# Query bias moved out of the matmul into ScalarE activations, with the feature map, semaphores and setup scratch adjusted to match

A Trainium2 kernel in raw Bass, reviewed for correctness before it was run.

## The reference

~~~python
import numpy as np
import jax
import jax.numpy as jnp
def _softmax(x, axis=-1):
    return jax.nn.softmax(x, axis=axis)
def _gelu(x):
    return jax.nn.gelu(x, approximate=True)
def _silu(x):
    return jax.nn.silu(x)
def _sigmoid(x):
    return jax.nn.sigmoid(x)
def _layernorm(x, axis=-1, eps=1e-05):
    m = jnp.mean(x, axis=axis, keepdims=True)
    v = jnp.var(x, axis=axis, keepdims=True)
    return (x - m) / jnp.sqrt(v + eps)
def _scatter_add(tgt, idx, src, axis=0):
    return tgt.at[idx].add(src)
def _segment_sum(src, seg, n):
    return jax.ops.segment_sum(src, seg, n)
kernel_name = 'mk_hybrid_d1_jaxref_r4_bd9baf'
def setup_inputs(seed: int=0):
    np.random.seed(seed)
    _w = jnp.asarray
    def _L0_attn_a_setup():
        import jax, jax.numpy as jnp
        import numpy as np
        NUM_HEADS = 16
        D_MODEL = 256
        HEAD_DIM = D_MODEL // NUM_HEADS
        EPS = 1e-06
        def _feature_map(x):
            return jax.nn.elu(x) + 1.0
        key = jax.random.key(seed)
        ks = jax.random.split(key, 9)
        B, S, D = (4, 2048, D_MODEL)
        scale = 1.0 / np.sqrt(D)
        inputs_q = jax.random.normal(ks[0], (B, S, D), dtype=jnp.float32)
        Wq = jax.random.normal(ks[1], (D, D), dtype=jnp.float32) * scale
        Wk = jax.random.normal(ks[2], (D, D), dtype=jnp.float32) * scale
        Wv = jax.random.normal(ks[3], (D, D), dtype=jnp.float32) * scale
        Wo = jax.random.normal(ks[4], (D, D), dtype=jnp.float32) * scale
        bq = jnp.zeros((D,), jnp.float32)
        bk = jnp.zeros((D,), jnp.float32)
        bv = jnp.zeros((D,), jnp.float32)
        bo = jnp.zeros((D,), jnp.float32)
        return {'inputs_q': inputs_q, 'Wq': Wq, 'bq': bq, 'Wk': Wk, 'bk': bk, 'Wv': Wv, 'bv': bv, 'Wo': Wo, 'bo': bo}
    _L0_attn_a_in = _L0_attn_a_setup()
    def _L0_attn_b_setup():
        import jax, jax.numpy as jnp
        import numpy as np
        B, CTX, DIMS, HEAD = (8, 1024, 256, 16)
        HD = DIMS // HEAD
        EPS = 1e-05
        THRESH = 0.01
        FACTOR = 0.1
        MAX_IT = 3
        def _ln(x, w):
            m = jnp.mean(x, axis=-1, keepdims=True)
            v = jnp.mean((x - m) ** 2, axis=-1, keepdims=True)
            return (x - m) * jax.lax.rsqrt(v + EPS) * w
        key = jax.random.key(seed)
        ks = jax.random.split(key, 9)
        w = lambda k, shp: jax.random.normal(k, shp, jnp.float32) * 0.02
        return {'x': jax.random.normal(ks[0], (B, CTX, DIMS), jnp.float32), 'qw': w(ks[1], (DIMS, DIMS)), 'qb': jnp.zeros((DIMS,), jnp.float32), 'kw': w(ks[2], (DIMS, DIMS)), 'vw': w(ks[3], (DIMS, DIMS)), 'vb': jnp.zeros((DIMS,), jnp.float32), 'ow': w(ks[4], (DIMS, DIMS)), 'ob': jnp.zeros((DIMS,), jnp.float32), 'lna_w': jnp.ones((DIMS,), jnp.float32), 'lnb_w': jnp.ones((DIMS,), jnp.float32), 'lnc_w': jnp.ones((HD,), jnp.float32), 'lnd_w': jnp.ones((HD,), jnp.float32), 'lqw': w(ks[5], (HD, HD)), 'lqb': jnp.zeros((HD,), jnp.float32), 'lkw': w(ks[6], (HD, HD)), 'lkb': jnp.zeros((HD,), jnp.float32), 'lvw': w(ks[7], (HD, HD)), 'lvb': jnp.zeros((HD,), jnp.float32)}
    _L0_attn_b_in = _L0_attn_b_setup()
    def _L0_ffn_setup():
        import jax, jax.numpy as jnp
        import numpy as np
        D_MODEL = 256
        EXPERT_DIM = 128
        N_EXPERTS = 8
        TOP_K = 2
        def _sq_relu(h):
            return jnp.square(jax.nn.relu(h))
        key = jax.random.key(seed)
        ks = jax.random.split(key, 6)
        s = 0.02
        x = jax.random.normal(ks[0], (2, 512, D_MODEL), dtype=jnp.float32)
        Ws1 = jax.random.normal(ks[1], (D_MODEL, EXPERT_DIM), dtype=jnp.float32) * s
        Ws2 = jax.random.normal(ks[2], (EXPERT_DIM, D_MODEL), dtype=jnp.float32) * s
        W1 = jax.random.normal(ks[3], (N_EXPERTS, D_MODEL, EXPERT_DIM), dtype=jnp.float32) * s
        W2 = jax.random.normal(ks[4], (N_EXPERTS, EXPERT_DIM, D_MODEL), dtype=jnp.float32) * s
        Wr = jax.random.normal(ks[5], (D_MODEL, N_EXPERTS), dtype=jnp.float32) * s
        return {'x': x, 'Ws1': Ws1, 'Ws2': Ws2, 'W1': W1, 'W2': W2, 'Wr': Wr}
    _L0_ffn_in = _L0_ffn_setup()
    _d = {'L0_attn_a_inputs_q': _L0_attn_a_in['inputs_q'], 'L0_attn_a_Wq': _L0_attn_a_in['Wq'], 'L0_attn_a_bq': _L0_attn_a_in['bq'], 'L0_attn_a_Wk': _L0_attn_a_in['Wk'], 'L0_attn_a_bk': _L0_attn_a_in['bk'], 'L0_attn_a_Wv': _L0_attn_a_in['Wv'], 'L0_attn_a_bv': _L0_attn_a_in['bv'], 'L0_attn_a_Wo': _L0_attn_a_in['Wo'], 'L0_attn_a_bo': _L0_attn_a_in['bo'], 'L0_attn_b_qw': _L0_attn_b_in['qw'], 'L0_attn_b_qb': _L0_attn_b_in['qb'], 'L0_attn_b_kw': _L0_attn_b_in['kw'], 'L0_attn_b_vw': _L0_attn_b_in['vw'], 'L0_attn_b_vb': _L0_attn_b_in['vb'], 'L0_attn_b_ow': _L0_attn_b_in['ow'], 'L0_attn_b_ob': _L0_attn_b_in['ob'], 'L0_attn_b_lna_w': _L0_attn_b_in['lna_w'], 'L0_attn_b_lnb_w': _L0_attn_b_in['lnb_w'], 'L0_attn_b_lnc_w': _L0_attn_b_in['lnc_w'], 'L0_attn_b_lnd_w': _L0_attn_b_in['lnd_w'], 'L0_attn_b_lqw': _L0_attn_b_in['lqw'], 'L0_attn_b_lqb': _L0_attn_b_in['lqb'], 'L0_attn_b_lkw': _L0_attn_b_in['lkw'], 'L0_attn_b_lkb': _L0_attn_b_in['lkb'], 'L0_attn_b_lvw': _L0_attn_b_in['lvw'], 'L0_attn_b_lvb': _L0_attn_b_in['lvb'], 'L0_ffn_Ws1': _L0_ffn_in['Ws1'], 'L0_ffn_Ws2': _L0_ffn_in['Ws2'], 'L0_ffn_W1': _L0_ffn_in['W1'], 'L0_ffn_W2': _L0_ffn_in['W2'], 'L0_ffn_Wr': _L0_ffn_in['Wr']}
    _x0 = _d['L0_attn_a_inputs_q']
    _d['L0_attn_a_inputs_q'] = jax.random.normal(jax.random.fold_in(jax.random.key(seed), 1), (4, 2048, 256), dtype=_x0.dtype)
    del _x0
    return _d
def reference(L0_attn_a_inputs_q, L0_attn_a_Wq, L0_attn_a_bq, L0_attn_a_Wk, L0_attn_a_bk, L0_attn_a_Wv, L0_attn_a_bv, L0_attn_a_Wo, L0_attn_a_bo, L0_attn_b_qw, L0_attn_b_qb, L0_attn_b_kw, L0_attn_b_vw, L0_attn_b_vb, L0_attn_b_ow, L0_attn_b_ob, L0_attn_b_lna_w, L0_attn_b_lnb_w, L0_attn_b_lnc_w, L0_attn_b_lnd_w, L0_attn_b_lqw, L0_attn_b_lqb, L0_attn_b_lkw, L0_attn_b_lkb, L0_attn_b_lvw, L0_attn_b_lvb, L0_ffn_Ws1, L0_ffn_Ws2, L0_ffn_W1, L0_ffn_W2, L0_ffn_Wr):
    def _L0_attn_a_ref(inputs_q, Wq, bq, Wk, bk, Wv, bv, Wo, bo):
        import jax, jax.numpy as jnp
        import numpy as np
        NUM_HEADS = 16
        D_MODEL = 256
        HEAD_DIM = D_MODEL // NUM_HEADS
        EPS = 1e-06
        def _feature_map(x):
            return jax.nn.elu(x) + 1.0
        B, S, D = inputs_q.shape
        H, Dh = (NUM_HEADS, HEAD_DIM)
        q = (inputs_q @ Wq + bq).reshape(B, S, H, Dh)
        k = (inputs_q @ Wk + bk).reshape(B, S, H, Dh)
        v = (inputs_q @ Wv + bv).reshape(B, S, H, Dh)
        q = _feature_map(q)
        k = _feature_map(k)
        kv = jnp.einsum('bkhd,bkhm->bhdm', k, v)
        out = jnp.einsum('bqhd,bhdm->bqhm', q, kv)
        normalizer = jnp.einsum('bqhd,bkhd->bqh', q, k)
        normalizer = jnp.maximum(normalizer, EPS)
        out = out / normalizer[..., None]
        out = out.reshape(B, S, D)
        return out @ Wo + bo
    def _L0_attn_b_ref(x, qw, qb, kw, vw, vb, ow, ob, lna_w, lnb_w, lnc_w, lnd_w, lqw, lqb, lkw, lkb, lvw, lvb):
        import jax, jax.numpy as jnp
        import numpy as np
        B, CTX, DIMS, HEAD = (8, 1024, 256, 16)
        HD = DIMS // HEAD
        EPS = 1e-05
        THRESH = 0.01
        FACTOR = 0.1
        MAX_IT = 3
        def _ln(x, w):
            m = jnp.mean(x, axis=-1, keepdims=True)
            v = jnp.mean((x - m) ** 2, axis=-1, keepdims=True)
            return (x - m) * jax.lax.rsqrt(v + EPS) * w
        b, ctx, dims = x.shape
        q = _ln(x, lna_w) @ qw.T + qb
        xb = _ln(x, lnb_w)
        k = xb @ kw.T
        v = xb @ vw.T + vb
        split = lambda t: t.reshape(b, ctx, HEAD, HD).transpose(0, 2, 1, 3)
        query, key_t, value = (split(q), split(k), split(v))
        eff = min(ctx, HEAD)
        kn = _ln(key_t[:, :, :eff, :] @ lkw.T + lkb, lnd_w)
        vi = value[:, :, :eff, :] @ lvw.T + lvb
        scale = 1.0 / np.sqrt(HD)
        def step(qcur):
            qn = _ln(qcur[:, :, :eff, :] @ lqw.T + lqb, lnc_w)
            logits = jnp.einsum('bhqd,bhkd->bhqk', qn, kn) * scale
            attn = jax.nn.softmax(logits, axis=-1) @ vi
            return jnp.zeros_like(qcur).at[:, :, :eff, :].set(attn)
        prev = jnp.zeros_like(query)
        attn_out = jnp.zeros_like(query)
        qcur = query
        done = jnp.asarray(False)
        for it in range(MAX_IT):
            iter_out = step(qcur)
            diff = jnp.mean(jnp.abs(iter_out - prev))
            brk = (diff < THRESH + FACTOR * diff) & jnp.asarray(it > 0) & ~done
            attn_out = jnp.where(done, attn_out, iter_out)
            prev = jnp.where(done, prev, iter_out)
            qcur = jnp.where(done | brk, qcur, qcur + iter_out)
            done = done | brk
        out = attn_out.transpose(0, 2, 1, 3).reshape(b, ctx, dims)
        return out @ ow.T + ob
    def _L0_ffn_ref(x, Ws1, Ws2, W1, W2, Wr):
        import jax, jax.numpy as jnp
        import numpy as np
        D_MODEL = 256
        EXPERT_DIM = 128
        N_EXPERTS = 8
        TOP_K = 2
        def _sq_relu(h):
            return jnp.square(jax.nn.relu(h))
        shape = x.shape
        xf = x.reshape(-1, D_MODEL)
        out_shared = _sq_relu(xf @ Ws1) @ Ws2
        logits = xf @ Wr
        top_vals, top_idx = jax.lax.top_k(logits, TOP_K)
        rw = jax.nn.softmax(top_vals.astype(jnp.float32), axis=-1).astype(x.dtype)
        onehot = jax.nn.one_hot(top_idx, N_EXPERTS, dtype=x.dtype)
        prob = jnp.einsum('tk,tke->te', rw, onehot)
        prob = jnp.trunc(prob)
        h = _sq_relu(jnp.einsum('td,edf->tef', xf, W1))
        y = jnp.einsum('tef,efd->ted', h, W2)
        out_routed = jnp.einsum('ted,te->td', y, prob)
        return (out_shared + out_routed).reshape(shape)
    x = L0_attn_a_inputs_q
    x = x + _L0_attn_a_ref(_layernorm(x, axis=-1), L0_attn_a_Wq, L0_attn_a_bq, L0_attn_a_Wk, L0_attn_a_bk, L0_attn_a_Wv, L0_attn_a_bv, L0_attn_a_Wo, L0_attn_a_bo)
    x = x + _L0_ffn_ref(_layernorm(x, axis=-1), L0_ffn_Ws1, L0_ffn_Ws2, L0_ffn_W1, L0_ffn_W2, L0_ffn_Wr)
    x = x + _L0_attn_b_ref(_layernorm(x, axis=-1), L0_attn_b_qw, L0_attn_b_qb, L0_attn_b_kw, L0_attn_b_vw, L0_attn_b_vb, L0_attn_b_ow, L0_attn_b_ob, L0_attn_b_lna_w, L0_attn_b_lnb_w, L0_attn_b_lnc_w, L0_attn_b_lnd_w, L0_attn_b_lqw, L0_attn_b_lqb, L0_attn_b_lkw, L0_attn_b_lkb, L0_attn_b_lvw, L0_attn_b_lvb)
    x = x + _L0_ffn_ref(_layernorm(x, axis=-1), L0_ffn_Ws1, L0_ffn_Ws2, L0_ffn_W1, L0_ffn_W2, L0_ffn_Wr)
    return x
_drawn_inputs = setup_inputs
def setup_inputs(seed=0):
    import zlib
    import numpy as np
    out = dict(_drawn_inputs(seed))
    spreads = {'L0_attn_a_bq': (0.0, 0.8),
     'L0_attn_a_bk': (0.0, 0.8),
     'L0_attn_a_bv': (0.0, 0.1),
     'L0_attn_a_bo': (0.0, 0.1),
     'L0_attn_b_qb': (0.0, 0.8),
     'L0_attn_b_vb': (0.0, 0.8),
     'L0_attn_b_ob': (0.0, 0.1),
     'L0_attn_b_lna_w': (1.0, 0.6),
     'L0_attn_b_lnb_w': (1.0, 0.6),
     'L0_attn_b_lnc_w': (1.0, 0.6),
     'L0_attn_b_lnd_w': (1.0, 0.6),
     'L0_attn_b_lqb': (0.0, 0.8),
     'L0_attn_b_lkb': (0.0, 0.8),
     'L0_attn_b_lvb': (0.0, 0.8)}
    factors = {'L0_attn_a_Wq': 8.0,
     'L0_attn_a_Wk': 4.072,
     'L0_attn_b_qw': 8.0,
     'L0_attn_b_kw': 8.0,
     'L0_attn_b_vw': 8.0,
     'L0_attn_b_ow': 8.0,
     'L0_attn_b_lqw': 8.0,
     'L0_attn_b_lkw': 8.0,
     'L0_attn_b_lvw': 8.0}
    for name, (base, spread) in spreads.items():
        noise = np.random.default_rng([zlib.crc32(name.encode()), seed]).standard_normal(out[name].shape)
        drawn = base * np.exp(spread * noise) if base else spread * noise
        out[name] = jnp.asarray(drawn.astype(out[name].dtype))
    for name, factor in factors.items():
        out[name] = (out[name] * factor).astype(out[name].dtype)
    return out
~~~

## The kernel before

This version passed the check below.

Parts that the change does not touch are left out, as marked.

~~~python
from contextlib import ExitStack
import concourse.bass as bass
from concourse import mybir
F32 = mybir.dt.float32
F32R = mybir.dt.float32r
BF16 = mybir.dt.bfloat16
I32 = mybir.dt.int32
ALU = mybir.AluOpType
ACT = mybir.ActivationFunctionType
AX = mybir.AxisListType.X
P = 128
B, S, D = 4, 2048, 256
C = D // P
H, HD = 16, 16
HC = H // C
T = 4
GT = T * P
G = S // GT
NG = B * G
F = 128
NE = 8
KVW = P + HC
LN_EPS = 1e-5
NORM_EPS = 1e-6
SPT = 16
SP = B * SPT
ITERS = 3
THRESH, FACTOR = 0.01, 0.1
# ... lines 29 to 33 left out
def hybrid_kernel(nc, x_in, Wq, bq, Wk, bk, Wv, bv, Wo, bo, qw, qb, kw, vw, vb, ow, ob,
# ... lines 35 to 38 left out
    def rows(w):
        return w.rearrange("(c p) n -> p c n", p=P)
    def row(v):
        return v.rearrange("(o n) -> o n", o=1)
    with ExitStack() as ctx:
        def sb(name, shape, dt=F32):
            return ctx.enter_context(nc.sbuf_tensor(name, shape, dt))
        def ps(name):
            return ctx.enter_context(nc.psum_tensor(name, [P, 2, 512], F32))
        def sem(name):
            return ctx.enter_context(nc.semaphore(name))
        x_all = sb("x_all", [P, NG * T, D])
        q_all = sb("q_all", [P, NG * C, GT])
        kv_all = sb("kv_all", [P, B * C, KVW])
        ident = sb("ident", [P, P])
        head_mask = sb("head_mask", [P, HC])
        ones_row = sb("ones_row", [P, GT], BF16)
        bias3 = sb("bias3", [P, 2 * D], BF16)
        ob_rows = sb("ob_rows", [P, D])
        wo_hi, wo_lo = sb("wo_hi", [P, C, D], F32R), sb("wo_lo", [P, C, D], F32R)
        o_hi, o_lo = sb("o_hi", [P, C, GT], F32R), sb("o_lo", [P, C, GT], F32R)
        ws1 = sb("ws1", [P, C, F])
        ws2 = sb("ws2", [P, D])
        wr = sb("wr", [P, C, NE])
        routed_flag = sb("routed_flag", [1, 1], I32)
        wr_tmp = sb("wr_tmp", [P, C * NE])
        wr_max = sb("wr_max", [1, 4])
        ones_f = sb("ones_f", [P, P])
        minus_half = sb("minus_half", [P, H])
        minus_one = sb("minus_one", [P, 1])
# ... lines 69 to 79 left out
        SCR = 9 * 1024 + 8
        scratch = sb("scratch", [P, SCR])
        used = [0]
        def part(n):
            a = scratch[:, used[0]:used[0] + n]
            used[0] += n
            assert used[0] <= SCR
            return a
        xn = [part(T * (D + 1)).rearrange("p (t d) -> p t d", t=T) for _ in range(2)]
        k_tok = part(T * D).rearrange("p (t d) -> p t d", t=T)
        exp_kq = part(T * D)
        exp_k = exp_kq.rearrange("p (t d) -> p t d", t=T)
        exp_q = exp_kq.rearrange("p (c n) -> p c n", c=C)
        setup_start = used[0]
        wq_raw = part(C * D).rearrange("p (c n) -> p c n", c=C)
        wk_raw = part(C * D).rearrange("p (c n) -> p c n", c=C)
        bias_rows = part(2 * D)
        bpart = part(2 * D).bitcast(BF16).rearrange("p (k n) -> p k n", k=2)
        wv, wo_raw = [part(C * D).rearrange("p (c n) -> p c n", c=C) for _ in range(2)]
        bv_rows, bo_rows = part(D), part(D)
        kv_tmp = part(C * P).rearrange("p (c n) -> p c n", c=C)
        g_sb = part(C * (D + 1)).rearrange("p (c n) -> p c n", c=C)
        used[0] = 0
        o_tok = part(T * D).rearrange("p (k n) -> p k n", k=T * C)
        y2 = part(T * D).rearrange("p (t d) -> p t d", t=T)
        y3 = part(T * D).rearrange("p (t d) -> p t d", t=T)
        x2t = part(C * GT).rearrange("p (c n) -> p c n", c=C)
        used[0] = setup_start
        q_cur = [part(C * GT).rearrange("p (c n) -> p c n", c=C) for _ in range(2)]
        x3t = part(C * GT).rearrange("p (c n) -> p c n", c=C)
        h2, h3 = part(GT), part(GT)
        x_out = part(T * D).rearrange("p (t d) -> p t d", t=T)
        with ExitStack() as pass1_memory:
            def sb1(name, shape):
                return pass1_memory.enter_context(nc.sbuf_tensor(name, shape, F32R))
# ... lines 115 to 118 left out
        PT, PA, PB, PG = ps("PT"), ps("PA"), ps("PB"), ps("PG")
# ... lines 120 to 148 left out
        dsum = after_raw(8)
        out_cur = after_raw(D, SP)
        later_q = [q_all[:, (b * G + 1) * C:(b * G + 2) * C, :].rearrange("p k n -> p (k n)") for b in range(B)]
        kn_mask = [later_q[0][:, c * HC * SP:(c + 1) * HC * SP] for c in range(C)]
        lg, pr, pr_t = [piece[0:SP, :] for piece in later_q[1:]]
        last_q = [carve(q_all[:, (b * G + 2) * C:(b * G + 3) * C, :].rearrange("p k n -> p (k n)")) for b in range(2)]
        out_prev, dif, att = [last_q[0](D, SP) for _ in range(3)]
        tmpd, x_s_out = [last_q[1](D, SP) for _ in range(2)]
        h_s = last_q[1](SP)
        w_loaded = sem("w_loaded")
        w2_loaded = sem("w2_loaded")
        wr_loaded = sem("wr_loaded")
        bias_loaded = sem("bias_loaded")
        consts = sem("consts")
        pool_setup = sem("pool_setup")
        setup_dve = sem("setup_dve")
        w_split = sem("w_split")
        bias_ready = sem("bias_ready")
        wr_sq, wr_sum, flag_ready = sem("wr_sq"), sem("wr_sum"), sem("flag_ready")
        x_loaded = [sem(f"x_loaded{g}") for g in range(G)]
        bn1, stat1, pow1, rstd1, norm1 = [sem(n) for n in ("bn1", "stat1", "pow1", "rstd1", "norm1")]
        bn2, stat2, pow2, rstd2, norm2 = [sem(n) for n in ("bn2", "stat2", "pow2", "rstd2", "norm2")]
        bn3, stat3, pow3, rstd3, norm3 = [sem(n) for n in ("bn3", "stat3", "pow3", "rstd3", "norm3")]
        t1_mm, t1_hi, t1_lo = sem("t1_mm"), sem("t1_hi"), sem("t1_lo")
        k_mm, k_exp, k_done = sem("k_mm"), sem("k_exp"), sem("k_done")
        q_mm, q_exp, q_done = sem("q_mm"), sem("q_exp"), sem("q_done")
        g_mm, g_copied, gt_mm, gt_copied, kv_mm, kv_step, kv_done = [
            sem(n) for n in ("g_mm", "g_copied", "gt_mm", "gt_copied", "kv_mm", "kv_step", "kv_done")]
        q_copied, o_mm, o_max, o_inv, o_done = [sem(n) for n in ("q_copied", "o_mm", "o_max", "o_inv", "o_done")]
        ot_mm, o_hi_done, o_lo_done, w_mm, w_added = [sem(n) for n in ("ot_mm", "o_hi_done", "o_lo_done", "w_mm", "w_added")]
        t2_mm, t2_done, f1_mm, f1_relu, f1_sq, f2_mm, f2_added = [
            sem(n) for n in ("t2_mm", "t2_done", "f1_mm", "f1_relu", "f1_sq", "f2_mm", "f2_added")]
        t3_mm, t3_done, f3_mm, f3_relu, f3_sq, f4_mm, f4_added = [
            sem(n) for n in ("t3_mm", "t3_done", "f3_mm", "f3_relu", "f3_sq", "f4_mm", "f4_added")]
        stored = sem("stored")
        bo_added, ob_added = sem("bo_added"), sem("ob_added")
        r_logits, r_step, r_gap_ready, r_exp, r_turn, r_w, r_hid, r_relu, r_sq, r_y = [
            sem(n) for n in ("r_logits", "r_step", "r_gap_ready", "r_exp", "r_turn", "r_w", "r_hid", "r_relu", "r_sq", "r_y")]
# ... lines 187 to 198 left out
        waits_passed = {"sp": sem("sp_waits_passed"), "act": sem("act_waits_passed"),
                        "dve": sem("dve_waits_passed"), "pool": sem("pool_waits_passed"), "pe": sem("pe_waits_passed")}
        def ge_apart(eng, name, sem_, value):
            ge(eng, sem_, value)
            if not isinstance(value, int):
# ... lines 204 to 219 left out
        PLACES = {(0, "x"): ("q",), (0, "y"): ("norm",), (1, "x"): ("turn q",), (1, "y"): ("logits",), (2, "before x"): ("max",),
                  (2, "y"): ("probs",), (3, "before x"): ("sum",), (3, "x"): ("out",), (3, "y"): ("next q",)}
        LAST_PLACES = {(0, "x"): ("q",), (0, "y"): ("norm",), (1, "x"): ("turn q", "logits", "max"), (1, "y"): ("probs", "sum"),
# ... lines 223 to 226 left out
            i = g * B + b
            if not isinstance(i, int):
                return i * 2 - 4 + second
            f4, f2 = min(max(i - 3, 0), NG), min(max(i - 1, 0), NG)
            return f4 + f2 + (1 if second and 0 <= i - 3 < NG else 0)
        def per_head(ap, k, p=P):
            return ap.rearrange("p (a h o) -> p a h o", a=k, o=1).to_broadcast([p, k, HC, HD])
        @block.sync
        def _(sp):
            sp.dma_start(x_all[:, 0:T, :], x_dram[0]).then_inc(x_loaded[0], 16)
            for dst, w in ((wq_raw, Wq), (wk_raw, Wk)):
                sp.dma_start(dst, rows(w)).then_inc(w_loaded, 16)
            for i, v in enumerate((bq, bk)):
                sp.dma_start(bias_rows[0:3, i * D:(i + 1) * D], row(v).to_broadcast([3, D])).then_inc(bias_loaded, 16)
            sp.dma_start(wr[:, :, :], rows(Wr)).then_inc(wr_loaded, 16)
            for g in range(1, G):
                sp.dma_start(x_all[:, g * T:(g + 1) * T, :], x_dram[g]).then_inc(x_loaded[g], 16)
            for dst, w in ((wv, rows(Wv)), (wo_raw, rows(Wo)),
                           (ws1[:, :, :], rows(Ws1)), (ws2[:, :], Ws2), (bv_rows[:, :], row(bv).to_broadcast([P, D])),
                           (bo_rows[:, :], row(bo).to_broadcast([P, D])), (ob_rows[:, :], row(ob).to_broadcast([P, D]))):
                sp.dma_start(dst, w).then_inc(w2_loaded, 16)
            with sp.Fori(1, B) as b:
                for g in range(G):
                    n = b * G + g
                    sp.wait_ge(stat1, T * (n - G + 1))
                    sp.dma_start(x_group(n), x_dram[bass.ds(n, 1)].rearrange("o p t d -> p (o t) d")).then_inc(x_loaded[g], 16)
            sp.wait_ge(flag_ready, 1)
            routed = sp.value_load(routed_flag[0:1, 0:1], min_val=0, max_val=1)
            def load_experts(k):
                with sp.If(routed > 0):
                    with sp.Fori(0, NE) as e:
                        sp.wait_ge(r_turn, k * (NE + 1) + e + 1)
                        sp.dma_start(w1e[:, :, :], W1[bass.ds(e, 1)].rearrange("o (c p) f -> p (o c) f", p=P)).then_inc(r_w, 16)
                        sp.dma_start(w2e[:, :], W2[bass.ds(e, 1)].rearrange("o f d -> f (o d)")).then_inc(r_w, 16)
                    ge_apart(sp, "sp", r_turn, (k + 1) * (NE + 1))
            def step(g, b):
# ... lines 263 to 268 left out
                if runs(lagged(g, b, 1)[0]):
                    load_experts(routed_ordinal(g, b, 1))
            sp.wait_ge(q_mm, NG)
            for dst, w in zip(raw4, (qw, kw, vw, ow)):
                sp.dma_start(dst, rows(w)).then_inc(c_wts, 16)
# ... lines 274 to 276 left out
            for dst, v in ((ob_b, ob), (lna_b, lna_w), (lnb_b, lnb_w)):
                sp.dma_start(dst, row(v).to_broadcast([SP, D])).then_inc(c_vecs, 16)
            for dst, w in zip(l_rows, (lqw, lkw, lvw)):
                for h in range(HC):
# ... lines 281 to 284 left out
            for dst, v in ((lqb_b, lqb), (lkb_b, lkb), (lvb_b, lvb), (lnc_b, lnc_w), (lnd_b, lnd_w)):
                sp.dma_start(dst, row(v).to_broadcast([SP, HD])).then_inc(c_vecs, 16)
            step(1, 0)
            sp.wait_ge(f2_added, B)
# ... lines 289 to 297 left out
            load_experts(2 * NG)
            sp.wait_ge(stored, 16 * NG)
            sp.wait_ge(c_final, 1)
            for b in range(B):
# ... lines 302 to 304 left out
        def _(pool):
# ... lines 306 to 317 left out
            nc.gpsimd.memset(ones_f[:, :], 1.0).then_inc(consts, 1)
            nc.gpsimd.memset(ones_row[:, :], 1.0).then_inc(consts, 1)
            for i in range(2):
                nc.gpsimd.memset(xn[i][:, :, D:D + 1], 1.0).then_inc(consts, 1)
            pool.wait_ge(pool_setup, mask.n)
            nc.gpsimd.tensor_copy(norm_inv[:, 0, 0:1], ident[:, 0:1]).then_inc(consts, 1)
            def rstd(slot, j, stat, powed, done, normed):
                mean, var = ln_mv[:, slot, :, 0], ln_mv[:, slot, :, 1]
                pool.wait_ge(stat, T * (j + 1))
                ge_apart(pool, "pool", normed, T * j)
                nc.gpsimd.tensor_scalar(ln_rstd[:, slot, :], var, LN_EPS, None, ALU.add).then_inc(powed, 1)
                pool.wait_ge(powed, 3 * j + 1)
                nc.gpsimd.tensor_tensor(ln_rstd[:, slot, :], ln_rstd[:, slot, :], minus_half[:, 0:T], ALU.pow).then_inc(powed, 1)
                pool.wait_ge(powed, 3 * j + 2)
                nc.gpsimd.tensor_tensor(ln_shift[:, slot, :], mean, ln_rstd[:, slot, :], ALU.mult).then_inc(powed, 1)
                ge_apart(pool, "pool", powed, 3 * j + 3)
                nc.gpsimd.tensor_scalar(ln_shift[:, slot, :], ln_shift[:, slot, :], -1.0, None, ALU.mult).then_inc(done, 1)
            def ln1(n):
                rstd(0, n, stat1, pow1, rstd1, norm1)
            def add_row(n, rows_, done):
                nc.gpsimd.tensor_tensor(x_group(n), x_group(n), rows_[:, :].rearrange("p (o d) -> p o d", o=1).to_broadcast([P, T, D]),
                                        ALU.add).then_inc(done, 1)
            def add_bo(n):
                ge_apart(pool, "pool", norm1, T * (n + 1))
# ... lines 342 to 348 left out
            def copy_q(g, b, ahead):
                i, n, bi = lagged(g, b, -ahead)
                if runs(i):
                    ge(pool, o_mm, i - 1)
                    nc.gpsimd.tensor_copy(q_cur[bi % 2], q_all[:, bass.ds(n * C, C), :]).then_inc(q_copied, 1)
            def step(g, b):
                r, nr, _ = lagged(g, b, 1)
# ... lines 356 to 367 left out
            def chain_rstd(k):
                pool.wait_ge(c_stat, k + 1)
                nc.gpsimd.tensor_scalar(s_rs[:, 0:1], s_mv[:, 1:2], LN_EPS, None, ALU.add).then_inc(c_pool, 1)
                pool.wait_ge(c_pool, k + 1)
                nc.gpsimd.tensor_tensor(s_rs[:, 1:2], s_rs[:, 0:1], minus_half[0:SP, 0:1], ALU.pow).then_inc(c_rstd, 1)
            def chain_rstd16(k):
                ge_apart(pool, "pool", c_var, k + 1)
                nc.gpsimd.tensor_scalar(st16[2], st16[2], 1.0 / HD, LN_EPS, ALU.mult, ALU.add).then_inc(c_pool16, 1)
                pool.wait_ge(c_pool16, k + 1)
                nc.gpsimd.tensor_tensor(st16[3], st16[2], minus_half[0:SP, :], ALU.pow).then_inc(c_rstd16, 1)
# ... lines 378 to 394 left out
        def _(act):
            def normalise(dst, n, slot, j, ready, done):
                ge_apart(act, "act", ready, j + 1)
                for t in range(T):
                    nc.scalar.activation(dst[:, t:t + 1, 0:D], x_tile(n, t), ACT.Identity, scale=ln_rstd[:, slot, t:t + 1],
                                         bias=ln_shift[:, slot, t:t + 1]).then_inc(done, 1)
            def ln1(n, g):
                ge_apart(act, "act", g_mm, n - 1)
# ... lines 403 to 408 left out
            for hi, raw in ((wq_hi, wq_raw), (wk_hi, wk_raw)):
                nc.scalar.activation(hi[:, :, :], raw, ACT.Copy).then_inc(w_split, 1)
            ln1(0, 0)
            t1(0, 0)
            def pass1(b, last):
                for g in range(G):
                    n = b * G + g
                    if not (last and g == G - 1):
                        ln1(n + 1, g + 1)
                    act.wait_ge(k_mm, n + 1)
                    ge(act, q_done, n)
                    nc.scalar.activation(exp_k, four(PB), ACT.Exp, bias=minus_one[:, 0:1]).then_inc(k_exp, 1)
                    if g == 0 and not (isinstance(b, int) and b == 0):
                        transposed_g(b - 1)
                    act.wait_ge(q_mm, n + 1)
                    act.wait_ge(k_done, n + 1)
                    nc.scalar.activation(exp_q, PA[:, :, :], ACT.Exp, bias=minus_one[:, 0:1]).then_inc(q_exp, 1)
                    if not (last and g == G - 1):
                        t1(n + 1, g + 1)
            def transposed_g(b):
                act.wait_ge(gt_mm, b + 1)
                ge(act, kv_mm, b)
                nc.scalar.activation(g_t[:, :, :], PG[:, :, 0:D], ACT.Copy).then_inc(gt_copied, 1)
            act.wait_ge(setup_dve, 1)
            pass1(0, False)
            act.wait_ge(w2_loaded, 16 * 7)
            nc.scalar.activation(wo_hi[:, :, :], wo_raw, ACT.Copy).then_inc(w_split, 1)
            with act.Fori(1, B - 1) as b:
                pass1(b, False)
            pass1(B - 1, True)
            transposed_g(B - 1)
            act.wait_ge(flag_ready, 1)
            routed = act.value_load(routed_flag[0:1, 0:1], min_val=0, max_val=1)
            act.wait_ge(g_mm, NG)
            act.wait_ge(q_done, NG)
            def run_experts(k, n_tok, relu):
                with act.If(routed > 0):
                    act.wait_ge(r_gap_ready, k + 1)
                    nc.scalar.activation(r_gap[:, 1, :], r_gap[:, 0, :], ACT.Exp).then_inc(r_exp, 1)
                    with act.Fori(0, NE) as e:
                        act.wait_ge(r_hid, k * NE + e + 1)
                        nc.scalar.activation(relu, PT[:, 1, 0:n_tok], ACT.Relu).then_inc(r_relu, 1)
            def step(g, b):
                i = g * B + b
# ... lines 453 to 470 left out
                if runs(r):
                    act.wait_ge(f1_mm, r + 1)
                    ge(act, f2_mm, r)
                    nc.scalar.activation(h2, PA[:, 0, :], ACT.Relu).then_inc(f1_relu, 1)
                    act.wait_ge(f1_relu, r + 1)
                    nc.scalar.activation(h2, h2, ACT.Square).then_inc(f1_sq, 1)
# ... lines 477 to 482 left out
                if softmax_here:
                    act.wait_ge(c_lg, it + 1)
                    nc.scalar.activation(pr, lg, ACT.Exp).then_inc(c_pr, 1)
                if runs(r):
                    run_experts(routed_ordinal(g, b, 1), GT, h2)
                if runs(u):
                    act.wait_ge(f3_mm, u + 1)
                    ge(act, f4_mm, u)
                    nc.scalar.activation(h3, PA[:, 1, :], ACT.Relu).then_inc(f3_relu, 1)
                    act.wait_ge(f3_relu, u + 1)
                    nc.scalar.activation(h3, h3, ACT.Square).then_inc(f3_sq, 1)
# ... lines 494 to 511 left out
            act.wait_ge(c_hid, 1)
            nc.scalar.activation(h_s, PA[:, 1, 0:SP], ACT.Relu).then_inc(c_relu, 1)
            run_experts(2 * NG, SP, h_s)
        @block.vector
        def _(dve):
            links = [0]
            def link(ins):
                ins.then_inc(c_link, 1)
                links[0] += 1
# ... lines 521 to 530 left out
                stats(n, 0, n, bn1, stat1, rstd1)
            def t1(n, g):
                dve.wait_ge(t1_hi, n + 1)
                ge(dve, q_mm, n)
                nc.vector.tensor_tensor(xt_lo[:, :, :], PT[:, :, :], xt_hi[:, :, :].bitcast(F32),
                                        ALU.subtract).then_inc(t1_lo, 1)
            nc.vector.memset(minus_one[:, :], -1.0).then_inc(setup_dve, 1)
            nc.vector.memset(bias3[:, :], 0.0).then_inc(setup_dve, 1)
            ln1(0, 0, 0)
            for i, (lo, hi, raw) in enumerate(((wq_lo, wq_hi, wq_raw), (wk_lo, wk_hi, wk_raw))):
                dve.wait_ge(w_split, i + 1)
                nc.vector.tensor_tensor(lo[:, :, :], raw, hi[:, :, :].bitcast(F32), ALU.subtract).then_inc(setup_dve, 1)
            dve.wait_ge(bias_loaded, 32)
            dve.wait_ge(consts, 5)
            link(nc.vector.tensor_scalar(bias_rows[0:3, 0:2 * D], bias_rows[0:3, 0:2 * D], 1.0, None, ALU.add))
            link(nc.vector.tensor_copy(bpart[0:3, 0, :], bias_rows[0:3, :]))
            link(nc.vector.tensor_tensor(bias_rows[0:3, :], bias_rows[0:3, :], bpart[0:3, 0, :], ALU.subtract))
            link(nc.vector.tensor_copy(bpart[0:3, 1, :], bias_rows[0:3, :]))
            link(nc.vector.tensor_tensor(bias_rows[0:3, :], bias_rows[0:3, :], bpart[0:3, 1, :], ALU.subtract))
            link(nc.vector.tensor_scalar(bias_rows[0:3, :], bias_rows[0:3, :], ident[0:3, 2:3], None, ALU.mult))
            link(nc.vector.scalar_tensor_tensor(bias_rows[0:3, :], bpart[0:3, 1, :], ident[0:3, 1:2], bias_rows[0:3, :], ALU.mult, ALU.add))
            nc.vector.scalar_tensor_tensor(bias3[0:3, :], bpart[0:3, 0, :], ident[0:3, 0:1], bias_rows[0:3, :],
                                           ALU.mult, ALU.add).then_inc(bias_ready, 1)
            dve.wait_ge(wr_loaded, 16)
            nc.vector.tensor_tensor(wr_tmp[:, :], wr[:, :, :].rearrange("p c e -> p (c e)"),
                                    wr[:, :, :].rearrange("p c e -> p (c e)"), ALU.mult).then_inc(wr_sq, 1)
            t1(0, 0)
# ... lines 558 to 560 left out
            link(nc.vector.tensor_scalar(wr_max[0:1, 1:2], wr_max[0:1, 0:1], WR_NORM2_BOUND, None, ALU.is_lt))
            nc.vector.tensor_scalar(routed_flag[0:1, 0:1], wr_max[0:1, 1:2], -1.0, 1.0, ALU.mult, ALU.add).then_inc(flag_ready, 1)
            def pass1(b, last):
                for g in range(G):
                    n = b * G + g
                    later_batch = not (isinstance(b, int) and b == 0)
                    if g == 0 and later_batch:
                        copy_g(b - 1)
                    dve.wait_ge(k_exp, n + 1)
                    ge(dve, g_mm, n)
                    nc.vector.scalar_tensor_tensor(k_tok, exp_k, 1.0, four(PB), ALU.min, ALU.max).then_inc(k_done, 1)
                    if not (last and g >= G - 2):
                        ln1(n + 2, g + 2, b)
                    if g == 0 and later_batch:
                        batch_kv(b - 1)
                    dve.wait_ge(q_exp, n + 1)
                    nc.vector.scalar_tensor_tensor(q_all[:, bass.ds(n * C, C), :], exp_q, 1.0, PA[:, :, :],
                                                   ALU.min, ALU.max).then_inc(q_done, 1)
                    if not (last and g == G - 1):
                        t1(n + 1, g + 1)
            def copy_g(b):
                dve.wait_ge(g_mm, (b + 1) * G)
                ge(dve, kv_done, 2 * C * b)
                ge(dve, gt_mm, b)
                nc.vector.tensor_copy(g_sb[:, :, :], PG[:, :, 0:D + 1]).then_inc(g_copied, 1)
            def batch_kv(b):
                dve.wait_ge(kv_mm, b + 1)
                for c in range(C):
                    nc.vector.scalar_tensor_tensor(kv_tmp[:, c, :], bv_rows[:, c * P:(c + 1) * P], g_sb[:, c, D:D + 1],
                                                   PG[:, c, D:D + P], ALU.mult, ALU.add).then_inc(kv_step, 1)
                for c in range(C):
                    dve.wait_ge(kv_step, C * b + c + 1)
# ... lines 593 to 597 left out
                    nc.vector.tensor_scalar(dst[:, :, P:KVW].rearrange("p o h -> p (o h)"), head_mask[:, :],
                                            g_sb[:, c, D:D + 1], None, ALU.mult).then_inc(kv_done, 1)
            pass1(0, False)
            dve.wait_ge(w_split, 3)
# ... lines 602 to 608 left out
            def run_experts(k, added, count, p, tiles, x_of, y, h):
                with dve.If(routed > 0):
# ... lines 611 to 620 left out
                    dve.wait_ge(r_exp, k + 1)
                    nc.vector.tensor_scalar(r_gap[0:p, 2, 0:tiles], r_gap[0:p, 1, 0:tiles], 1.0, None, ALU.add).then_inc(r_step, 1)
                    dve.wait_ge(r_step, 4 * k + 3)
                    nc.vector.tensor_scalar(r_gap[0:p, 3, 0:tiles], r_gap[0:p, 2, 0:tiles], 1.0, None, ALU.is_le).then_inc(r_step, 1)
                    dve.wait_ge(r_step, 4 * k + 4)
                    for t in range(tiles):
# ... lines 627 to 639 left out
                    ge_apart(dve, "dve", r_turn, (k + 1) * (NE + 1))
            dve.wait_ge(norm1, T * NG)
            dve.wait_ge(g_mm, NG)
            def step(g, b):
                i, n, _ = lagged(g, b, 0)
# ... lines 645 to 668 left out
                if runs(v):
                    dve.wait_ge(f4_mm, v + 1)
                    ge(dve, stored, 16 * v)
                    nc.vector.tensor_tensor(x_out, four(PB), x_group(nv), ALU.add).then_inc(f4_added, 1)
                    run_experts(routed_ordinal(g, b, 0), f4_added, v + 1, P, T, lambda t: x_out[:, t:t + 1, :], four(PB), h3)
                if runs(i):
# ... lines 675 to 681 left out
                if runs(i):
                    dve.wait_ge(w_mm, i + 1)
                    dve.wait_ge(bo_added, NG)
                    nc.vector.tensor_tensor(x_group(n), four(PB), x_group(n), ALU.add).then_inc(w_added, 1)
                    dve.wait_ge(w_added, i + 1)
                    stats(n, 0, i, bn2, stat2, rstd2)
                if runs(r):
                    dve.wait_ge(f2_mm, r + 1)
                    dve.wait_ge(ob_added, r + 1)
                    nc.vector.tensor_tensor(x_group(nr), four(PG), x_group(nr), ALU.add).then_inc(f2_added, 1)
                    run_experts(routed_ordinal(g, b, 1), f2_added, r + 1, P, T, lambda t: x_tile(nr, t), four(PG), h2)
                attention_b(g, b, "y")
# ... lines 694 to 711 left out
            TURNS = 10
# ... lines 713 to 718 left out
            def prepare(i, place):
# ... lines 720 to 753 left out
                elif (i, place) == (6, "y"):
                    dve.wait_ge(c_klin, 1)
                    nc.vector.tensor_tensor(heads(vi), heads(PG[0:SP, 1, 0:D]), over_heads(lvb_b), ALU.add).then_inc(c_klin_read, 1)
                    nc.vector.tensor_tensor(heads(lin), heads(PG[0:SP, 0, 0:D]), over_heads(lkb_b), ALU.add).then_inc(c_klin_read, 1)
                    dve.wait_ge(c_klin_read, 2)
                    center16(lambda k, ins: link(ins))
# ... lines 760 to 779 left out
            def iterate(name, it, last_one):
                lgh = lg.rearrange("p (h s) -> p h s", s=SP)
                prh = pr.rearrange("p (h s) -> p h s", s=SP)
                if name == "q":
                    if last_one:
                        stop_after_second()
                    dve.wait_ge(c_qlin, it + 1)
                    nc.vector.tensor_tensor(heads(lin), heads(PA[0:SP, 1, 0:D]), over_heads(lqb_b), ALU.add).then_inc(c_lin, 1)
                    dve.wait_ge(c_lin, it + 1)
                    center16(lambda k, ins: turn(it, k, ins))
# ... lines 790 to 793 left out
                elif name == "turn q":
                    dve.wait_ge(c_qnt, it + 1)
                    nc.vector.tensor_copy(qn_t, chunked(PA[:, 1, 0:C * SP])).then_inc(c_qnt_sb, 1)
                elif name == "logits":
                    dve.wait_ge(c_logit, it + 1)
                    nc.vector.scalar_tensor_tensor(lgh, PG[0:SP, :, :].rearrange("p b (h s) -> p (b h) s", s=SP), HD ** -0.5,
                                                   neg_mask.rearrange("p (o s) -> p o s", o=1).to_broadcast([SP, H, SP]),
                                                   ALU.mult, ALU.add).then_inc(c_scaled, 1)
                elif name == "max":
                    dve.wait_ge(c_scaled, it + 1)
# ... lines 804 to 811 left out
                elif name == "out":
                    dve.wait_ge(c_pv, it + 1)
                    nc.vector.tensor_tensor(heads(out_cur), heads(PA[0:SP, 1, 0:D]), over_feats(inv16), ALU.mult).then_inc(c_outs, 1)
                    dve.wait_ge(c_outs, it + 1)
                    if not last_one:
                        turn(it, 10, nc.vector.tensor_tensor(dif, out_cur, out_prev, ALU.subtract))
                        nc.vector.tensor_reduce(dsum[0:SP, 0:1], dif, AX, ALU.add, apply_absolute_value=True).then_inc(c_dsum, 1)
                elif name == "next q":
                    dve.wait_ge(c_outt, it + 1)
                    nc.vector.tensor_tensor(qcur_t, chunked(PG[:, 0, 0:C * SP]), qcur_t, ALU.add).then_inc(c_q_sb, 1)
            def stop_after_second():
                dve.wait_ge(c_diff, 1)
# ... lines 824 to 835 left out
            link(nc.vector.tensor_scalar(tmpd, out_prev, dsum[0:SP, 3:4], None, ALU.mult))
            nc.vector.scalar_tensor_tensor(att, out_cur, dsum[0:SP, 4:5], tmpd, ALU.mult, ALU.add).then_inc(c_att, 1)
            dve.wait_ge(c_att_t, 1)
            nc.vector.tensor_copy(att_t, PT[:, 1, 0:C * SP].rearrange("p (c n) -> p c n", c=C)).then_inc(c_att_t_sb, 1)
# ... lines 840 to 850 left out
            dve.wait_ge(c_ffn, 1)
            nc.vector.tensor_tensor(x_s_out, PB[0:SP, 1, 0:D], xs, ALU.add).then_inc(c_added, 1)
            dve.wait_ge(c_added, 1)
            run_experts(2 * NG, c_added, 1, SP, 1, lambda t: x_s_out.rearrange("p (t d) -> p t d", t=1), four(PB)[:, 2:3, :], h_s)
            nc.vector.tensor_copy(dsum[0:SP, 7:8], x_s_out[:, 0:1]).then_inc(c_final, 1)
        @block.tensor
        def _(pe):
# ... lines 858 to 868 left out
                    last = mm(PG[0:P, 0, 0:NE], ones_f[:, :], wr_tmp[:, c * NE:(c + 1) * NE], start=(c == 0), stop=(c == C - 1))
                last.then_inc(wr_sum, 1)
            pe.wait_ge(consts, 5)
            t1(0, 0)
            column_norms()
            pe.wait_ge(setup_dve, 4)
            pe.wait_ge(bias_ready, 1)
            def k_product(n, g):
                pe.wait_ge(t1_lo, n + 1)
                ge(pe, k_done, n)
                for t in range(T):
                    dst = four(PB)[:, t, :]
                    mm(dst, ones_row[:, 0:P], bias3[:, D:2 * D], start=True, stop=False)
                    for c in range(C):
                        hi, lo = (x[:, c, t * P:(t + 1) * P] for x in (xt_hi, xt_lo))
                        mm(dst, hi, wk_hi[:, c, :], start=False, stop=False)
                        mm(dst, hi, wk_lo[:, c, :], start=False, stop=False)
                        last = mm(dst, lo, wk_hi[:, c, :], start=False, stop=(c == C - 1))
                last.then_inc(k_mm, 1)
            def q_product(n, g, batch):
                ge(pe, q_done, n)
                for o in range(C):
                    if batch is not None and o == C - 1:
                        kv_product(batch)
                    dst, cols = PA[:, o, :], slice(o * P, (o + 1) * P)
                    mm(dst, bias3[:, cols], ones_row[:, :], start=True, stop=False)
                    for c in range(C):
                        hi, lo = xt_hi[:, c, :], xt_lo[:, c, :]
                        mm(dst, wq_hi[:, c, cols], hi, start=False, stop=False)
                        mm(dst, wq_hi[:, c, cols], lo, start=False, stop=False)
                        last = mm(dst, wq_lo[:, c, cols], hi, start=False, stop=(c == C - 1))
                last.then_inc(q_mm, 1)
            def g_product(n, g):
                pe.wait_ge(k_done, n + 1)
                for t in range(T):
                    for c in range(C):
                        last = mm(PG[:, c, 0:D + 1], k_tok[:, t, c * P:(c + 1) * P], xn[g % 2][:, t, :],
                                  start=(g == 0 and t == 0), stop=(g == G - 1 and t == T - 1))
                last.then_inc(g_mm, 1)
            def g_transposes(b):
                pe.wait_ge(g_copied, b + 1)
# ... lines 910 to 949 left out
                    last.then_inc(r_logits, 1)
                    with pe.Fori(0, NE) as e:
                        pe.wait_ge(r_w, 32 * (k * NE + e + 1))
                        for c in range(C):
                            last = mm(PT[:, 1, 0:tiles * p], w1e[:, c, :], xt[:, c, :], start=(c == 0), stop=(c == C - 1))
                        last.then_inc(r_hid, 1)
                        pe.wait_ge(r_sq, k * NE + e + 1)
                        for t in range(tiles):
                            last = mm(y[0:p, t, :], h[:, t * P:t * P + p], w2e[:, :], start=True, stop=True)
                        last.then_inc(r_y, 1)
                    pe.wait_ge(r_turn, (k + 1) * (NE + 1))
            pe.wait_ge(setup_dve, 5)
            pe.wait_ge(q_done, NG)
            pe.wait_ge(k_done, NG)
            def transposes(dst, src, done):
                for c in range(C):
                    for t in range(T):
                        last = nc.tensor.transpose(dst[:, c, t * P:(t + 1) * P], src[:, t, c * P:(c + 1) * P], ident[:, :])
                last.then_inc(done, 1)
            def hidden(dst, xt, done, copied, before, each):
                for c in range(C):
                    if c == 0 or each:
                        pe.wait_ge(copied, before + c + 1)
                    last = mm(dst, ws1[:, c, :], xt[:, c, :], start=(c == 0), stop=(c == C - 1))
                last.then_inc(done, 1)
# ... lines 975 to 1183 left out
_NAMES = ["inputs_q", "Wq", "bq", "Wk", "bk", "Wv", "bv", "Wo", "bo"]
_NAMES_B = ["qw", "qb", "kw", "vw", "vb", "ow", "ob", "lna_w", "lnb_w", "lnc_w", "lnd_w", "lqw", "lqb", "lkw", "lkb", "lvw", "lvb"]
_NAMES_F = ["Ws1", "Ws2", "W1", "W2", "Wr"]
_INS = [f"L0_attn_a_{n}" for n in _NAMES] + [f"L0_attn_b_{n}" for n in _NAMES_B] + [f"L0_ffn_{n}" for n in _NAMES_F]
def kernel(**inputs):
# ... lines 1189 to 1194 left out
    for name in _INS:
        a = _np.ascontiguousarray(inputs[name])
        arrays[f"in_{name}_dram"] = a
        args.append(nc.dram_tensor(f"in_{name}_dram", a.shape, _mybir.dt.from_np(a.dtype), kind="ExternalInput").ap())
    args.append(nc.dram_tensor("out_0_dram", (B, S, D), _mybir.dt.float32, kind="ExternalOutput").ap())
# ... lines 1200 to 1203 left out
~~~

## The change

The query projection of the linear attention no longer adds its bias through an extra bf16 matmul against a row of ones. The bias is loaded with features on partitions into `bq_col`, and ScalarE applies it while it reads PSUM, once for `Exp` into `exp_q` and once for `Relu` straight into `q_all`. VectorE then forms elu(z)+1 as min(exp(z), 1) + relu(z), in place in `q_all`. TensorE may reuse `PA` as soon as ScalarE has read it, and `ones_row`, `bias3`, `bias_rows` and `bpart` shrink because only the key bias still goes through them.

~~~diff
--- before.py
+++ after.py
@@ -51,10 +51,11 @@
         q_all = sb("q_all", [P, NG * C, GT])
         kv_all = sb("kv_all", [P, B * C, KVW])
         ident = sb("ident", [P, P])
         head_mask = sb("head_mask", [P, HC])
-        ones_row = sb("ones_row", [P, GT], BF16)
-        bias3 = sb("bias3", [P, 2 * D], BF16)
+        ones_row = sb("ones_row", [P, P], BF16)
+        bias3 = sb("bias3", [P, D], BF16)
+        bq_col = sb("bq_col", [P, C])
         ob_rows = sb("ob_rows", [P, D])
         wo_hi, wo_lo = sb("wo_hi", [P, C, D], F32R), sb("wo_lo", [P, C, D], F32R)
         o_hi, o_lo = sb("o_hi", [P, C, GT], F32R), sb("o_lo", [P, C, GT], F32R)
         ws1 = sb("ws1", [P, C, F])
@@ -92,10 +93,10 @@
         exp_q = exp_kq.rearrange("p (c n) -> p c n", c=C)
         setup_start = used[0]
         wq_raw = part(C * D).rearrange("p (c n) -> p c n", c=C)
         wk_raw = part(C * D).rearrange("p (c n) -> p c n", c=C)
-        bias_rows = part(2 * D)
-        bpart = part(2 * D).bitcast(BF16).rearrange("p (k n) -> p k n", k=2)
+        bias_rows = part(D)
+        bpart = part(D).bitcast(BF16).rearrange("p (k n) -> p k n", k=2)
         wv, wo_raw = [part(C * D).rearrange("p (c n) -> p c n", c=C) for _ in range(2)]
         bv_rows, bo_rows = part(D), part(D)
         kv_tmp = part(C * P).rearrange("p (c n) -> p c n", c=C)
         g_sb = part(C * (D + 1)).rearrange("p (c n) -> p c n", c=C)
@@ -157,9 +158,9 @@
         h_s = last_q[1](SP)
         w_loaded = sem("w_loaded")
         w2_loaded = sem("w2_loaded")
         wr_loaded = sem("wr_loaded")
-        bias_loaded = sem("bias_loaded")
+        bias_loaded, bq_loaded = sem("bias_loaded"), sem("bq_loaded")
         consts = sem("consts")
         pool_setup = sem("pool_setup")
         setup_dve = sem("setup_dve")
         w_split = sem("w_split")
@@ -170,9 +171,9 @@
         bn2, stat2, pow2, rstd2, norm2 = [sem(n) for n in ("bn2", "stat2", "pow2", "rstd2", "norm2")]
         bn3, stat3, pow3, rstd3, norm3 = [sem(n) for n in ("bn3", "stat3", "pow3", "rstd3", "norm3")]
         t1_mm, t1_hi, t1_lo = sem("t1_mm"), sem("t1_hi"), sem("t1_lo")
         k_mm, k_exp, k_done = sem("k_mm"), sem("k_exp"), sem("k_done")
-        q_mm, q_exp, q_done = sem("q_mm"), sem("q_exp"), sem("q_done")
+        q_mm, q_exp, q_relu, q_done = sem("q_mm"), sem("q_exp"), sem("q_relu"), sem("q_done")
         g_mm, g_copied, gt_mm, gt_copied, kv_mm, kv_step, kv_done = [
             sem(n) for n in ("g_mm", "g_copied", "gt_mm", "gt_copied", "kv_mm", "kv_step", "kv_done")]
         q_copied, o_mm, o_max, o_inv, o_done = [sem(n) for n in ("q_copied", "o_mm", "o_max", "o_inv", "o_done")]
         ot_mm, o_hi_done, o_lo_done, w_mm, w_added = [sem(n) for n in ("ot_mm", "o_hi_done", "o_lo_done", "w_mm", "w_added")]
@@ -235,10 +236,11 @@
         def _(sp):
             sp.dma_start(x_all[:, 0:T, :], x_dram[0]).then_inc(x_loaded[0], 16)
             for dst, w in ((wq_raw, Wq), (wk_raw, Wk)):
                 sp.dma_start(dst, rows(w)).then_inc(w_loaded, 16)
-            for i, v in enumerate((bq, bk)):
-                sp.dma_start(bias_rows[0:3, i * D:(i + 1) * D], row(v).to_broadcast([3, D])).then_inc(bias_loaded, 16)
+            sp.dma_start(bias_rows[0:3, :], row(bk).to_broadcast([3, D])).then_inc(bias_loaded, 16)
+            with nc.allow_non_contiguous_dma(reason="a short bias vector, features on partitions"):
+                sp.dma_start(bq_col[:, :], bq.rearrange("(c p) -> p c", p=P)).then_inc(bq_loaded, 16)
             sp.dma_start(wr[:, :, :], rows(Wr)).then_inc(wr_loaded, 16)
             for g in range(1, G):
                 sp.dma_start(x_all[:, g * T:(g + 1) * T, :], x_dram[g]).then_inc(x_loaded[g], 16)
             for dst, w in ((wv, rows(Wv)), (wo_raw, rows(Wo)),
@@ -421,16 +423,21 @@
                     if g == 0 and not (isinstance(b, int) and b == 0):
                         transposed_g(b - 1)
                     act.wait_ge(q_mm, n + 1)
                     act.wait_ge(k_done, n + 1)
-                    nc.scalar.activation(exp_q, PA[:, :, :], ACT.Exp, bias=minus_one[:, 0:1]).then_inc(q_exp, 1)
+                    for c in range(C):
+                        nc.scalar.activation(exp_q[:, c, :], PA[:, c, :], ACT.Exp, bias=bq_col[:, c:c + 1]).then_inc(q_exp, 1)
+                    for c in range(C):
+                        nc.scalar.activation(q_all[:, bass.ds(n * C + c, 1), :], PA[:, c:c + 1, :], ACT.Relu,
+                                             bias=bq_col[:, c:c + 1]).then_inc(q_relu, 1)
                     if not (last and g == G - 1):
                         t1(n + 1, g + 1)
             def transposed_g(b):
                 act.wait_ge(gt_mm, b + 1)
                 ge(act, kv_mm, b)
                 nc.scalar.activation(g_t[:, :, :], PG[:, :, 0:D], ACT.Copy).then_inc(gt_copied, 1)
             act.wait_ge(setup_dve, 1)
+            act.wait_ge(bq_loaded, 16)
             pass1(0, False)
             act.wait_ge(w2_loaded, 16 * 7)
             nc.scalar.activation(wo_hi[:, :, :], wo_raw, ACT.Copy).then_inc(w_split, 1)
             with act.Fori(1, B - 1) as b:
@@ -539,11 +546,11 @@
             ln1(0, 0, 0)
             for i, (lo, hi, raw) in enumerate(((wq_lo, wq_hi, wq_raw), (wk_lo, wk_hi, wk_raw))):
                 dve.wait_ge(w_split, i + 1)
                 nc.vector.tensor_tensor(lo[:, :, :], raw, hi[:, :, :].bitcast(F32), ALU.subtract).then_inc(setup_dve, 1)
-            dve.wait_ge(bias_loaded, 32)
+            dve.wait_ge(bias_loaded, 16)
             dve.wait_ge(consts, 5)
-            link(nc.vector.tensor_scalar(bias_rows[0:3, 0:2 * D], bias_rows[0:3, 0:2 * D], 1.0, None, ALU.add))
+            link(nc.vector.tensor_scalar(bias_rows[0:3, :], bias_rows[0:3, :], 1.0, None, ALU.add))
             link(nc.vector.tensor_copy(bpart[0:3, 0, :], bias_rows[0:3, :]))
             link(nc.vector.tensor_tensor(bias_rows[0:3, :], bias_rows[0:3, :], bpart[0:3, 0, :], ALU.subtract))
             link(nc.vector.tensor_copy(bpart[0:3, 1, :], bias_rows[0:3, :]))
             link(nc.vector.tensor_tensor(bias_rows[0:3, :], bias_rows[0:3, :], bpart[0:3, 1, :], ALU.subtract))
@@ -572,11 +579,11 @@
                     if not (last and g >= G - 2):
                         ln1(n + 2, g + 2, b)
                     if g == 0 and later_batch:
                         batch_kv(b - 1)
-                    dve.wait_ge(q_exp, n + 1)
-                    nc.vector.scalar_tensor_tensor(q_all[:, bass.ds(n * C, C), :], exp_q, 1.0, PA[:, :, :],
-                                                   ALU.min, ALU.max).then_inc(q_done, 1)
+                    ge_apart(dve, "dve", q_relu, C * (n + 1))
+                    q = q_all[:, bass.ds(n * C, C), :]
+                    nc.vector.scalar_tensor_tensor(q, exp_q, 1.0, q, ALU.min, ALU.add).then_inc(q_done, 1)
                     if not (last and g == G - 1):
                         t1(n + 1, g + 1)
             def copy_g(b):
                 dve.wait_ge(g_mm, (b + 1) * G)
@@ -877,25 +884,24 @@
                 pe.wait_ge(t1_lo, n + 1)
                 ge(pe, k_done, n)
                 for t in range(T):
                     dst = four(PB)[:, t, :]
-                    mm(dst, ones_row[:, 0:P], bias3[:, D:2 * D], start=True, stop=False)
+                    mm(dst, ones_row[:, :], bias3[:, :], start=True, stop=False)
                     for c in range(C):
                         hi, lo = (x[:, c, t * P:(t + 1) * P] for x in (xt_hi, xt_lo))
                         mm(dst, hi, wk_hi[:, c, :], start=False, stop=False)
                         mm(dst, hi, wk_lo[:, c, :], start=False, stop=False)
                         last = mm(dst, lo, wk_hi[:, c, :], start=False, stop=(c == C - 1))
                 last.then_inc(k_mm, 1)
             def q_product(n, g, batch):
-                ge(pe, q_done, n)
+                ge(pe, q_relu, C * n)
                 for o in range(C):
                     if batch is not None and o == C - 1:
                         kv_product(batch)
                     dst, cols = PA[:, o, :], slice(o * P, (o + 1) * P)
-                    mm(dst, bias3[:, cols], ones_row[:, :], start=True, stop=False)
                     for c in range(C):
                         hi, lo = xt_hi[:, c, :], xt_lo[:, c, :]
-                        mm(dst, wq_hi[:, c, cols], hi, start=False, stop=False)
+                        mm(dst, wq_hi[:, c, cols], hi, start=(c == 0), stop=False)
                         mm(dst, wq_hi[:, c, cols], lo, start=False, stop=False)
                         last = mm(dst, wq_lo[:, c, cols], hi, start=False, stop=(c == C - 1))
                 last.then_inc(q_mm, 1)
             def g_product(n, g):
@@ -958,9 +964,9 @@
                             last = mm(y[0:p, t, :], h[:, t * P:t * P + p], w2e[:, :], start=True, stop=True)
                         last.then_inc(r_y, 1)
                     pe.wait_ge(r_turn, (k + 1) * (NE + 1))
             pe.wait_ge(setup_dve, 5)
-            pe.wait_ge(q_done, NG)
+            pe.wait_ge(q_relu, C * NG)
             pe.wait_ge(k_done, NG)
             def transposes(dst, src, done):
                 for c in range(C):
                     for t in range(T):
~~~

## The check

The check is the build for the chip, then a run in the instruction-level simulator with its race detector on. The run must end, and the outputs must be finite and agree with the reference within bounds. The ways it can end:

A. it passes
B. a data race: two accesses to the same memory (SBUF, PSUM or DRAM) that nothing orders, a PSUM bank conflict among them
C. a semaphore race: a wait that different increments can meet, or an increment or clear that is not ordered with a wait and can change what the wait sees
D. deadlock or hang: instructions wait on each other for ever, whether the build finds the cycle, the simulator stops, or the run times out
E. NaN or inf turns up in an output or on the way
F. wrong values: finite, but they differ from the reference by more than the check allows
G. a read of memory that was never written or still holds another tile's data, or an access out of bounds
H. the build refuses the kernel: no space, an operand or instruction that the hardware rules do not allow, or a check of the builder such as low-precision accumulation
I. the chip stops the program with an error

## The review, before the run

**Scratch layout (highest risk).** `bias_rows` and `bpart` each shrink from 512 to 256 words. Every later setup buffer therefore moves down by up to 512 words, while the phase-2 overlay starting at `setup_start` does not move.
- `setup_start` is 2056 + 1024 + 1024 = 4104.
- Phase 2: `q_cur[0]` 4104–5128, `q_cur[1]` 5128–6152, `x3t` 6152–7176, `h2` 7176–7688, `h3` 7688–8200.
- Setup before: `bias_rows` 5128–5640, `bpart` 5640–6152, `wv` from 6152. `q_cur[1]` covered only buffers that die during setup.
- Setup now: `bias_rows` 5128–5384, `bpart` 5384–5640, `wv` 5640–6152, `wo_raw` 6152–6664, `bv_rows` and `bo_rows` up to 7176, `kv_tmp` up to 7432, `g_sb` up to 7946.

The upper half of `q_cur[1]` is now `wv`. TensorE reads `wv` in every `kv_product`, the last being batch B-1 after pass 1. That product needs `copy_g(B-1)`, which VectorE issues after its last `q_done`, then `g_transposes` and ScalarE's `transposed_g(B-1)`.

GpSimd writes `q_cur[1]` in `copy_q`, whose visible guard is `ge(pool, o_mm, i - 1)`. For i = 1 the bound is 0, so it orders nothing. The natural remaining guard is `q_done` reaching NG, because the copy reads `q_all`. That event precedes the last `kv_product`. Unless a left-out Pool line waits on `kv_mm` or `kv_done`, or the copy for i = 1 follows the first `rstd2`, nothing orders this write after TensorE's read of `wv`. Previously no such wait was needed.

The other new overlaps look safe. `x3t` over `wo_raw`, `bv_rows` and `bo_rows`, and `h2`/`h3` over `kv_tmp` and `g_sb`, are written only after `w_added`. That follows `dve.wait_ge(bo_added, NG)` and `w_mm`, which TensorE raises only after the last `kv_product` and a wait for `kv_done`.

**`exp_q`.** VectorE now waits only on `q_relu`, C*(n+1), not on `q_exp`. Both `Exp` instructions precede both `Relu` instructions on ScalarE, which the Trainium skill's PSUM page calls a strict FIFO queue. The last `Relu` therefore covers them. ScalarE rewrites the shared `exp_kq` only after `ge(act, q_done, n)` or `k_done`.

**`PA`.** Only ScalarE reads it in pass 1 now. `ge(pe, q_relu, C * n)` holds the next `q_product`, and `pe.wait_ge(q_relu, C * NG)` holds phase 2. For the next `q_product`, VectorE's `q_done` is still implied through `t1_lo`, because `t1(n + 1)` follows it in VectorE order and `k_product` waits for it.

**Counts.** `q_relu` gains C = 2 per trip, 32 over 16 trips; the waits ask for 2n, 2(n+1) and 32. `q_exp` has no visible waiter left. `bias_loaded` gets one DMA and a wait of 16; `bq_loaded` likewise. `consts` and `setup_dve` are unchanged.

**`q_all`.** ScalarE writes slots n*C and n*C+1; VectorE updates exactly those in place after the wait. No slot has an earlier writer in pass 1.

**Accumulation flags.** The bias matmul used to start each bank. `start=(c == 0)` on the first `wq_hi` product now does so, once per output bank.

**Shapes and layout.** `bq_col[p, c]` is bq[c*128+p], matching the feature rows of `PA[:, c, :]`. The strided load is 256 single-element runs, declared non-contiguous. `ones_row` at 128 columns suffices for the key bias. `bpart` still gives two bf16 rows of 256.

**Numerics.** For z > 0 the result is 1 + z, for z < 0 it is exp(z), as in the reference. z has a spread near 8, so exp stays far below fp32 overflow. The bias is now plain fp32.

**Least trust:** `bias_rows = part(D)` with `bpart = part(D)`, because they slide `wv` under `q_cur[1]`.

Chances: A 37, B 51, C 2, D 1, E 1, F 4, G 1, H 3, I 0.
Forecast: B.

## The result

The version failed with a data race.

~~~text
RaceCondition: Single-core race (core 0)
READ(scratch) without proper synchronization with prior op WRITE(scratch) which is Pool instruction #99, but this READ is only synchronized with Pool instructions through #98.
Prior Instruction I-1053 :  PL TensorCopy out=[dt.float32@scratch_set+5128:[[9224, 128], [1, 1024]]] in=[dt.float32@q_all_set+4096:[[16384, 128], [1, 1024]]]  update:S[q_copied]++1
Current Instruction I-7561 :  PE Matmult wait:S[gt_copied]>=4 out=[dt.float32@PG_set+256:[[1024, 128], [1, 128]]] in=[dt.float32@scratch_set+5640:[[9224, 128], [1, 128]], dt.float32@g_t_set:[[512, 128], [1, 128]]] start_tensor_calc=True stop_tensor_calc=False tile_size=(128, 128) tile_position=(0, 0) 
~~~

## The repair

A later version passed the same check. Against the failing version:

~~~diff
--- before.py
+++ after.py
@@ -90,18 +90,19 @@
         k_tok = part(T * D).rearrange("p (t d) -> p t d", t=T)
         exp_kq = part(T * D)
         exp_k = exp_kq.rearrange("p (t d) -> p t d", t=T)
         exp_q = exp_kq.rearrange("p (c n) -> p c n", c=C)
         setup_start = used[0]
         wq_raw = part(C * D).rearrange("p (c n) -> p c n", c=C)
         wk_raw = part(C * D).rearrange("p (c n) -> p c n", c=C)
         bias_rows = part(D)
         bpart = part(D).bitcast(BF16).rearrange("p (k n) -> p k n", k=2)
+        used[0] = setup_start + 2 * C * GT
         wv, wo_raw = [part(C * D).rearrange("p (c n) -> p c n", c=C) for _ in range(2)]
         bv_rows, bo_rows = part(D), part(D)
         kv_tmp = part(C * P).rearrange("p (c n) -> p c n", c=C)
         g_sb = part(C * (D + 1)).rearrange("p (c n) -> p c n", c=C)
         used[0] = 0
         o_tok = part(T * D).rearrange("p (k n) -> p k n", k=T * C)
         y2 = part(T * D).rearrange("p (t d) -> p t d", t=T)
         y3 = part(T * D).rearrange("p (t d) -> p t d", t=T)
         x2t = part(C * GT).rearrange("p (c n) -> p c n", c=C)
~~~

## Why

**Lines at fault.** `bias_rows = part(D)` and `bpart = part(D).bitcast(BF16)...` each give back 256 words of `scratch`. The setup buffers allocated after them slide down by 512 words. The phase-2 overlay restarts at `used[0] = setup_start` and does not move.

**Layout.** `setup_start` is 2056 + 1024 + 1024 = 4104. `wq_raw` and `wk_raw` take 512 words each, up to 5128.
- Before the change, `bias_rows` and `bpart` filled 5128–6152, and `wv` began at 6152.
- After it, they fill 5128–5640, and `wv` is 5640–6152.
- `q_cur[0]` is 4104–5128 and `q_cur[1]` is 5128–6152 in both versions.

So `q_cur[1]` used to cover only key and query bias scratch, which is dead after setup. Now its upper half is the whole of `wv`.

**The message.** Pool's TensorCopy writes 1024 words at `scratch_set+5128`, which is `q_cur[1]`. It reads `q_all_set+4096`; since 4096 = n*C*GT = n*1024, n is 4. With n = b*G + g and G = 4, that is g = 0, b = 1. Its ordinal is g*B + b = 1, and bi % 2 = 1 selects `q_cur[1]`.

The PE Matmult reads 128 columns at `scratch_set+5640`, the start of `wv`, and writes `PG_set+256`, the columns from D on in bank 0. It waits `S[gt_copied]>=4`. `transposed_g` raises `gt_copied` once per batch, so this is the key-value product of batch 3, the last one.

**Order of events.** The copy's printed guard is `ge(pool, o_mm, i - 1)`, a bound of 0 for i = 1. It holds nothing back. The tool names the copy as the prior operation and the matmul as the later one, with PE synchronised only through Pool instruction #98 while the copy is #99. Thus in the simulated run the copy came before the last use of `wv`. Had Pool waited for that product, the copy could not have come first.

**The repair.** Its one added line, `used[0] = setup_start + 2 * C * GT`, sets the next offset to 4104 + 2048 = 6152. `wv`, `wo_raw`, `bv_rows`, `bo_rows`, `kv_tmp` and `g_sb` return to the offsets of the version that passed first. `q_cur[0]` and `q_cur[1]` again lie over only `wq_raw`, `wk_raw`, `bias_rows`, `bpart` and an unused gap of 512 words. The two accesses no longer share bytes, so this cures the race and does not merely silence it. The repair has no other line, and the new query-bias path stands unchanged in the version that passed.

Making Pool wait for the last key-value product before that copy would also order the two accesses (not run).

**Not settled.** The Pool lines that call `copy_q` are left out, so what the copy did wait for is not shown. The run stopped at its first race. Whether the other shifted overlaps were safe, such as `x3t` over `bv_rows` and `bo_rows`, no run shows.

## On a chip

It would do harm on a chip whenever the copy lands first: all of `wv` would hold query features of batch 1, and the key-value matrices of batch 3 would be finite but wrong. This rests on the addresses in the code and the tool message, and on the Trainium skill's page "Trainium Architecture — The Big Picture", which says that engines run in parallel and meet only through semaphores. No chip run is shown.

## The review in hindsight

The forecast was right, and it named the cause as well as the letter. Two steps decided it. One was laying out `scratch` in numbers for both versions, which put `wv` at 5640–6152 under `q_cur[1]` at 5128–6152. The other was evaluating `ge(pool, o_mm, i - 1)` at i = 1, where the bound is 0. The tool's offsets 5128 and 5640 and its wait `S[gt_copied]>=4` match the copy and the last `kv_product`, that of batch B-1, which the review described.

The review put the conclusion under a condition ("Unless a left-out Pool line waits on `kv_mm` or `kv_done`"), which was fair, since those lines are not printed; the run showed that no such wait held the copy back. Its guess that the copy's remaining guard is `q_done` reaching NG is still unconfirmed. So is its verdict that the other new overlaps look safe, because the run stopped before testing them.

## What to carry to other kernels

When several layouts are carved from one scratch tensor by a running offset, shrinking one piece moves every later piece of that layout, and may put it under a different piece of the overlay. Recompute both layouts in numbers, and for each new overlap find the semaphore that orders the last use of the old buffer before the first write of the new one. Evaluate that wait at the first trips too: a lagged bound such as `i - 1` is 0 or less there and orders nothing. Pinning the offset, as the repair does, leaves the pieces allocated after it where they were in the version that passed.
